# A change to a kernel

A Trainium2 kernel in Tile for eight cores. Each change is traced through the code before it is run; then its result is given, and at the end why.

## The inputs

From the reference program:

~~~python
kernel_name = 'mk_adaln_ffn_d2_seqx_r4_01d0be'
~~~

The reference program's inputs, by name, type and shape, before any split over the cores:

~~~text
x: bfloat16 [16, 256, 256]
cond_1024: bfloat16 [16, 256]
L0_cond_W: bfloat16 [256, 512]
L0_cond_b: bfloat16 [256]
L0_cond_alpha: bfloat16 [256]
L0_ffn_gate_w: bfloat16 [256, 8]
L0_ffn_gate_b: bfloat16 [8]
L0_ffn_w1: bfloat16 [8, 256, 1024]
L0_ffn_b1: bfloat16 [8, 1024]
L0_ffn_w2: bfloat16 [8, 1024, 256]
L0_ffn_b2: bfloat16 [8, 256]
L1_cond_router_w: bfloat16 [8, 256]
L1_cond_router_t_w: bfloat16 [8, 256]
L1_cond_router_bias: bfloat16 [8]
L1_cond_sw1: bfloat16 [512, 256]
L1_cond_sw3: bfloat16 [512, 256]
L1_cond_sw2: bfloat16 [256, 512]
L1_cond_rw1: bfloat16 [8, 128, 256]
L1_cond_rw2: bfloat16 [8, 256, 128]
L1_ffn_w1: bfloat16 [1024, 256]
L1_ffn_b1: bfloat16 [1024]
L1_ffn_w2: bfloat16 [256, 1024]
L1_ffn_b2: bfloat16 [256]
~~~

## The kernel

This version passes the check below. Parts that the changes do not touch are left out, as marked.

~~~python
import concourse.bass as bass
import concourse.tile as tile
from concourse import mybir
from concourse.masks import make_identity
from concourse.libnrt import PhysicalAddress, get_dma_mask_from_physical, logical_to_physical_core_id
BF = mybir.dt.bfloat16
F16 = mybir.dt.float16
F32 = mybir.dt.float32
U32 = mybir.dt.uint32
A = mybir.AluOpType
AF = mybir.ActivationFunctionType
AX = mybir.AxisListType
ET = mybir.EngineType
GROUP = [list(range(8))]
MAGIC = 12582912.0
D = 256
T = 256
NEWTON = 5
def input_shard_spec():
    s = ("core_a", "core_b", "hbm")
    return {"x": (s, None, None), "cond_1024": (s, None)}
def kernel(tc, ins, outs):
    nc = tc.nc
    with tc.sbuf_pool(name="const", bufs=1) as cp:
        K(tc, ins, outs[0], cp).run()
class K:
    def __init__(self, tc, ins, out, cp):
        self.tc, self.nc, self.ins, self.out = tc, tc.nc, ins, out
        self.cp = cp
        nc = tc.nc
        self.V, self.S, self.G, self.PE = nc.vector, nc.scalar, nc.gpsimd, nc.tensor
    def bank(self, shape, dt=F32, name="pt"):
        return self.ps.tile(shape, dt, name=name, tag="b", bufs=self.nb)
    def c(self, shape, dt, name):
        return self.cp.tile(shape, dt, name=name)
    def t(self, shape, dt, name):
        return self.tp.tile(shape, dt, name=name)
    def tc_tile(self, shape, dt, name):
        return self.tp.tile(shape, dt, name=name, bufs=1)
    def run(self):
        with self.tc.sbuf_pool(name="mw", bufs=1) as self.mw:
            self.load()
            self.nb = 2
            with self.tc.psum_pool(name="psh", bufs=1, reuse_waits="tile") as self.ps:
                self.head()
            with self.tc.psum_pool(name="psr", bufs=1, reuse_waits="tile") as self.prt:
                self.route_tiles()
                with self.tc.psum_pool(name="ps0", bufs=1, reuse_waits="tile") as self.ps, self.tc.sbuf_pool(name="rnnp", bufs=1) as self.tp:
                    self.rnn()
                self.nb = 6
                with self.tc.sbuf_pool(name="fall", bufs=1, reuse_waits="tile") as self.tp, self.tc.psum_pool(name="psf", bufs=1, reuse_waits="tile") as self.ps:
                    self.route0()
            with self.tc.sbuf_pool(name="moep", bufs=2, reuse_waits="tile") as self.tp, self.tc.psum_pool(name="ps1", bufs=1, reuse_waits="tile") as self.ps:
                with self.tc.manual_schedule(engines={ET.PE, ET.Activation, ET.DVE, ET.Pool, ET.SP}):
                    self.moe()
        with self.tc.sbuf_pool(name="late", bufs=1, reuse_waits="tile") as self.cp, self.tc.sbuf_pool(name="latet", bufs=3, reuse_waits="tile") as self.tp:
            self.land = self.c([128, 4, 8, D], BF, "land")
            self.pid = self.nc.partition_id()
            self.nb = 4
            with self.tc.psum_pool(name="ps2", bufs=1, reuse_waits="tile") as self.ps:
                with self.tc.manual_schedule(engines={ET.PE, ET.Activation, ET.DVE}):
                    self.cond1()
                    self.quant_x()
                    self.ffn1()
                self.store()
    def load(self):
        nc, ins, c = self.nc, self.ins, self.c
        sy, ac = nc.sync, nc.scalar
        mw = lambda shape, name: self.mw.tile(shape, BF, name=name)
        self.vec0 = c([128, 8], BF, "vec0")
        self.vec = c([90, 128], BF, "vec")
        flat = lambda nm: (ins[nm][:, :].flatten() if len(ins[nm].shape) == 2 else ins[nm][:]).rearrange("(n p) -> n p", p=128)
        col = lambda nm: (ins[nm][:, :].flatten() if len(ins[nm].shape) == 2 else ins[nm][:]).rearrange("(n p) -> p n", p=128)
        with nc.allow_non_contiguous_dma("a few hundred elements, one per partition"):
            sy.dma_start(self.vec0[:, 0:2], col("L0_cond_b"))
            self.brow = c([1, D], BF, "brow")
            ac.dma_start(self.brow[:], ins["L0_cond_b"][None, :])
            ac.dma_start(self.vec0[:, 2:4], col("L0_cond_alpha"))
            ac.dma_start(self.vec0[:, 4:8], col("cond_1024"))
        self.xT = c([128, 2, 512], BF, "xT")
        self.WT = c([128, 4, D], BF, "WT")
        xf = ins["x"][:, :, :].flatten_outer_dims()
        sy.dma_start_transpose(self.WT[:, 2:4], ins["L0_cond_W"][:, D:2 * D])
        sy.dma_start_transpose(self.xT[:, :, 0:T], xf[0:T, :])
        sy.dma_start_transpose(self.xT[:, :, T:2 * T], xf[T:2 * T, :])
        sy.dma_start_transpose(self.WT[:, 0:2], ins["L0_cond_W"][:, 0:D])
        self.ident = c([128, 128], BF, "ident")
        make_identity(nc, self.ident[:])
        r0 = 0
        for nm, n in [("L1_ffn_b1", 8), ("L1_ffn_b2", 2), ("L0_ffn_b1", 64), ("L0_ffn_b2", 16)]:
            nc.gpsimd.dma_start(self.vec[r0:r0 + n, :], flat(nm))
            r0 += n
        self.gw = c([128, 2, 8], BF, "gw")
        sy.dma_start(self.gw[:], ins["L0_ffn_gate_w"][:, :].rearrange("(k p) e -> p k e", p=128))
        self.gb_bc = c([128, 8], BF, "gb_bc")
        sy.dma_start(self.gb_bc[:], ins["L0_ffn_gate_b"][None, :].to_broadcast([128, 8]))
        self.w1s = mw([128, 8, 2, 1024], "w1s")
        self.w2s = mw([128, 8, 8, D], "w2s")
        self.f1 = mw([128, 8, D], "f1")
        self.f2 = mw([128, 2, 1024], "f2")
        for e in range(8):
            if e == 2:
                sy.dma_start(self.f1[:], ins["L1_ffn_w1"][:, :].rearrange("(o p) i -> p o i", p=128))
                sy.dma_start(self.f2[:], ins["L1_ffn_w2"][:, :].rearrange("(o p) i -> p o i", p=128))
            sy.dma_start(self.w1s[:, e], ins["L0_ffn_w1"][e].rearrange("(k p) f -> p k f", p=128))
            sy.dma_start(self.w2s[:, e], ins["L0_ffn_w2"][e].rearrange("(k p) f -> p k f", p=128))
        self.s13T = c([128, 2, 8, 128], BF, "s13T")
        self.s2T = c([128, 4, 2, 128], BF, "s2T")
        self.r1T = c([128, 2, 8, 128], BF, "r1T")
        self.r2T = c([128, 8, 2, 128], BF, "r2T")
        self.f1T = c([128, 8, 2, 128], BF, "f1T")
        self.f2T = c([128, 2, 8, 128], F16, "f2T")
        self.rb_bc = c([128, 8], BF, "rb_bc")
        sy.dma_start(self.rb_bc[:], ins["L1_cond_router_bias"][None, :].to_broadcast([128, 8]))
        self.fb2_bc = c([128, D], BF, "fb2_bc")
        sy.dma_start(self.fb2_bc[:], ins["L1_ffn_b2"][None, :].to_broadcast([128, D]))
        self.rw_tok = c([8, 2, D], BF, "rw_tok")
# ... lines 118 to 125 left out
    def head(self):
        c, V, S, G, PE, ident = self.c, self.V, self.S, self.G, self.PE, self.ident
        self.vecT = c([128, 98], F32, "vecT")
        act0 = c([128, 1], F32, "act0")
# ... lines 130 to 134 left out
        V.memset(self.ones1[:], 1.0)
        pw = self.bank([128, 512], F32, "pw")
        for i in range(9):
            PE.matmul(pw[:], wz[:, 0:128], wz[:], start=True, stop=True)
        self.ident16 = c([128, 128], F16, "ident16")
        V.tensor_copy(self.ident16[:], ident[:])
        self.nid16 = c([128, 128], F16, "nid16")
        V.tensor_scalar(self.nid16[:], ident[:], -1.0, None, op0=A.mult)
        V.tensor_copy(self.vecT[:, 0:8], self.vec0[:])
        vecT = self.vecT
# ... lines 145 to 161 left out
        for s in range(2):
            V.tensor_scalar(self.xc[:, :, s * T:(s + 1) * T], self.xT[:, :, s * T:(s + 1) * T], 6e4, -6e4, op0=A.min, op1=A.max)
        self.dal = c([128, 2, 128], F16, "dal")
        self.dle = c([128, 2, 128], F16, "dle")
        for k in range(2):
            G.tensor_scalar(self.dle[:, k, :], ident[:], self.leak[:, k:k + 1], 0.0, op0=A.mult, op1=A.add)
        for k in range(2):
            G.tensor_scalar(self.dal[:, k, :], ident[:], self.nalpha[:, k:k + 1], 0.0, op0=A.mult, op1=A.add)
        self.Wh16 = c([128, 2, D], F16, "Wh16")
        G.tensor_copy(self.Wh16[:], self.WT[:, 0:2, :])
    def late_consts(self):
        c, V, G, PE, ident = self.c, self.V, self.G, self.PE, self.ident
        self.gw16 = c([128, 2, 8], F16, "gw16")
        G.tensor_copy(self.gw16[:], self.gw[:])
        self.iota8 = c([128, 8], F32, "iota8")
        G.iota(self.iota8[:], pattern=[[1, 8]], base=0, channel_multiplier=0, allow_small_or_imprecise_dtypes=True)
        self.sel8 = c([8, 8, 128], BF, "sel8")
        G.tensor_copy(self.sel8[:], ident[:8, :8].unsqueeze(2).to_broadcast([8, 8, 128]))
        self.ones = c([128, 128], F32, "ones")
        G.memset(self.ones[:], 1.0)
# ... lines 182 to 185 left out
        self.sel16 = c([8, 8, 128], F16, "sel16")
        G.tensor_copy(self.sel16[:], ident[:8, :8].unsqueeze(2).to_broadcast([8, 8, 128]))
        self.iota512 = c([128, 512], F16, "iota512")
        G.iota(self.iota512[:], pattern=[[1, 512]], base=1, channel_multiplier=0, allow_small_or_imprecise_dtypes=True)
        self.iotap = c([128, 8], F32, "iotap")
        G.iota(self.iotap[:], pattern=[[128, 8]], base=1, channel_multiplier=1, allow_small_or_imprecise_dtypes=True)
        self.ones_r = c([1, 128], F32, "ones_r")
        G.memset(self.ones_r[:], 1.0)
        self.identf = c([128, 128], F32, "identf")
        G.tensor_copy(self.identf[:], ident[:])
    def gates(self, s, pg, P):
        PE = self.PE
        for k in range(2):
            ks = slice(k * 128, (k + 1) * 128)
            for j in range(2):
                PE.matmul(pg[:, k, :], self.WT[:, 2 + j, ks], self.xT[:, j, s * T:(s + 1) * T], start=j == 0, stop=P is None and j == 1)
            if P is not None:
                for j in range(2):
                    PE.matmul(pg[:, k, :], self.Wh16[:, j, ks], P[:, j, 1:1 + T], start=False, stop=j == 1)
    def rnn(self):
        V, S, G, PE, t = self.V, self.S, self.G, self.PE, self.t
# ... lines 207 to 209 left out
        LAST = 4
        un = []
        K2 = range(2)
        one = lambda nm: self.ps.tile([128, T], F32, name=nm, tag=nm, bufs=1)
        prs = [one(f"pr{k}") for k in K2]
        pres = [one(f"pe{k}") for k in K2]
        for s in range(2):
# ... lines 217 to 221 left out
            z["pg"] = [one(f"pg{k}") if s else self.prt.tile([128, 512], F32, name=f"pg0{k}", tag=("psr", "ptk")[k], bufs=1) for k in K2]
# ... lines 223 to 225 left out
            un.append(z)
        def xpart(s):
            z = un[s]
            for k in K2:
                PE.matmul(z["pg"][k][:, 0:T], self.brow[:, k * 128:(k + 1) * 128], self.ones1[:], start=True, stop=False, skip_group_check=True)
        def zpart(s, it=0):
            z = un[s]
            for k in K2:
                ks = slice(k * 128, (k + 1) * 128)
                for j in K2:
                    PE.matmul(z["pg"][k][:, 0:T], self.WT[:, 2 + j, ks], self.xT[:, j, s * T:(s + 1) * T], start=it == LAST and j == 0, stop=j == 1, skip_group_check=True)
        def hpart(s, it, js):
            z = un[s]
            src = z["H"] if it in (1, LAST) else z["d"]
            if it:
                for j in js:
                    for k in K2:
                        PE.matmul(z["pg"][k][:, 0:T], self.Wh16[:, j, k * 128:(k + 1) * 128], src[:, j, 1:1 + T], start=False, stop=j == 1, skip_group_check=True)
        def sig(s, it, k):
            z = un[s]
            S.activation(z["g"][:, k, :], z["pg"][k][:, 0:T], AF.Sigmoid, bias=self.b0[:, k:k + 1] if it == LAST else 0.0)
        def mulu(s, it, k):
            z = un[s]
            V.tensor_tensor(z["u"][:, k, :], z["g"][:, k, :], z["x"][:, k, :], A.mult)
            if it == 0:
                V.tensor_tensor(z["u"][:, k, 0:1], z["u"][:, k, 0:1], self.lc[:, s, k:k + 1], A.add)
        def pre(s, it, k):
            z = un[s]
            if not it:
                return
            P = z["H"][:, k, 1:1 + T]
            if it < 3:
                PE.matmul(z["pe"][k][:], self.dle[:, k, :], P, start=True, stop=False)
            else:
                PE.matmul(z["pe"][k][:], id16[:], P, start=True, stop=False)
                PE.matmul(z["pe"][k][:], self.dal[:, k, :], P, start=False, stop=False)
            PE.matmul(z["pe"][k][:], id16[:], z["u"][:, k, :], start=False, stop=True)
        def tanh(s, it, k):
            z = un[s]
            dst = z["HT"] if it == LAST else z["f"]
            S.activation(dst[:, k, :], z["pe"][k][:] if it else z["u"][:, k, :], AF.Tanh)
        def sq(s, it, k):
            z = un[s]
            if it < 3 and k:
                S.activation(z["q"][:, k, :], z["f"][:, k, :], AF.Square)
            elif it < 3:
                V.tensor_tensor(z["q"][:, k, :], z["f"][:, k, :], z["f"][:, k, :], A.mult)
        def mm(s, it):
            z = un[s]
            if it == 3:
                G.tensor_tensor(z["m"][:], z["J"][:], z["H"][:, :, 1:1 + T], A.mult)
        def rpart(s, it, k):
            z = un[s]
            if not it:
                return
            PE.matmul(z["pr"][k][:], nid16[:], z["m"][:, k, :] if it == 3 else z["H"][:, k, 2:2 + T], start=True, stop=False)
            PE.matmul(z["pr"][k][:], id16[:], (z["HT"] if it == LAST else z["f"])[:, k, :], start=False, stop=True)
        def jac(s, it, k):
            z = un[s]
            if it < 3:
                a, b = (self.kleak[:, 2 + k:3 + k], self.kleak[:, k:k + 1]) if it == 0 else (self.nleak[:, k:k + 1], self.leak[:, k:k + 1])
                (G if k and it else V).tensor_scalar(z["J"][:, k, :], z["q"][:, k, :], a, b, op0=A.mult, op1=A.add)
        def scan(s, it, k):
            z = un[s]
            if it == 0:
                V.tensor_tensor_scan(z["H"][:, k, 2:2 + T], z["J"][:, k, :], z["f"][:, k, :], 0.0, op0=A.mult, op1=A.add)
            elif it < 3:
                V.tensor_tensor_scan(z["d"][:, k, 2:2 + T], z["J"][:, k, :], z["pr"][k][:], 0.0, op0=A.mult, op1=A.add)
            else:
                V.tensor_tensor_scan(z["H"][:, k, 2:2 + T], z["J"][:, k, :], z["pr"][k][:], self.vecT[:, 4 + 2 * s + k:5 + 2 * s + k], op0=A.mult, op1=A.add)
        def add(s, it, k):
            z = un[s]
            if it in (1, 2):
                G.tensor_tensor(z["H"][:, k, 2:2 + T], z["H"][:, k, 2:2 + T], z["d"][:, k, 2:2 + T], A.add)
# ... lines 300 to 327 left out
        with self.tc.manual_schedule(engines={ET.PE, ET.Activation, ET.DVE, ET.Pool}):
            xpart(0)
            xpart(1)
            zpart(0)
            zpart(1)
            for i in range(6):
                PE.matmul(prs[0][:], self.wz[:, 0:128], self.xT[:, 0, T:2 * T], start=True, stop=True)
            for s in K2:
                for k in K2:
# ... lines 337 to 349 left out
            self.psr = self.prt.tile([128, 512], F32, name="psr", tag="psr", bufs=1)
            f = (1, LAST)
            def tail_warm(n):
                for i in range(n):
                    PE.matmul(pres[i % 2][:], self.wz[:, 0:128], self.wz[:, 0:T], start=True, stop=True)
            hpart(*f, (1,))
            self.route_logits(0)
# ... lines 357 to 375 left out
            tail_warm(4)
            self.route_mask(1, True)
            self.route_counts()
            self.route_tok(1)
            tail_warm(8)
    def slow_rnn(self):
        V, S, G, PE, t, tc = self.V, self.S, self.G, self.PE, self.tc_tile, self.tc
        H = [t([128, 2, 258], F16, f"sH{s}") for s in range(2)]
        g, u, f, q, d = (t([128, 2, T], F16, f"s{n}") for n in "gufqd")
        J = t([128, 2, T], F16, "sJ")
# ... lines 386 to 388 left out
        def sweep(s, out):
            pg = self.bank([128, 2, T], F32, "spg")
            pre = self.bank([128, 2, T], F32, "spre")
            self.gates(s, pg, H[s])
            for k in range(2):
                S.activation(g[:, k, :], pg[:, k, :], AF.Sigmoid, bias=self.b0[:, k:k + 1])
            V.tensor_tensor(u[:], g[:], self.xc[:, :, s * T:(s + 1) * T], A.mult)
            for k in range(2):
                V.scalar_tensor_tensor(pre[:, k, :], H[s][:, k, 1:1 + T], self.leak[:, k:k + 1], u[:, k, :], op0=A.mult, op1=A.add)
            S.activation(out, pre[:], AF.Tanh)
        with tc.For_i(0, T):
            for s in range(2):
                sweep(s, f[:])
                V.tensor_tensor(q[:], f[:], f[:], A.mult)
                V.tensor_tensor(u[:], f[:], H[s][:, :, 2:2 + T], A.subtract)
                for k in range(2):
                    V.tensor_scalar(J[:, k, :], q[:, k, :], self.nleak[:, k:k + 1], self.leak[:, k:k + 1], op0=A.mult, op1=A.add)
                    V.tensor_tensor_scan(d[:, k, :], J[:, k, :], u[:, k, :], 0.0, op0=A.mult, op1=A.add)
                V.tensor_tensor(H[s][:, :, 2:2 + T], H[s][:, :, 2:2 + T], d[:], A.add)
                V.tensor_scalar(H[s][:, :, 2:2 + T], H[s][:, :, 2:2 + T], 1.0, -1.0, op0=A.min, op1=A.max)
        for s in range(2):
            sweep(s, self.HT[:, :, s * T:(s + 1) * T])
    def absmax(self, i):
        V = self.V
        if i == 0:
            c = self.c
            self.sw1 = c([128, 8], F32, "sw1")
            self.sw2 = c([128, 2], F32, "sw2")
            self.am2 = c([128, 2, 4], F32, "am2")
        if i < 4:
            V.tensor_reduce(self.sw1[:, i * 2:i * 2 + 2], self.f1[:, i * 2:i * 2 + 2], AX.X, A.max, apply_absolute_value=True)
        else:
            i -= 4
            V.tensor_reduce(self.am2[:, i // 2, (i % 2) * 2:(i % 2) * 2 + 2], self.f2[:, i // 2, (i % 2) * 512:(i % 2) * 512 + 512].rearrange("p (a b) -> p a b", a=2), AX.X, A.max, apply_absolute_value=True)
    def scales(self, w):
        V, c = self.V, self.c
        if w == 0:
            self.isw = c([128, 10], F32, "isw")
            sw, isw = self.sw1, self.isw[:, 0:8]
        else:
            V.tensor_reduce(self.sw2[:], self.am2[:], AX.X, A.max)
            sw, isw = self.sw2, self.isw[:, 8:10]
        V.tensor_scalar(sw[:], sw[:], 1e-8, 1.0 / 127.0, op0=A.max, op1=A.mult)
        V.reciprocal(isw, sw[:])
    def quantise(self, i):
        G, isw = self.G, self.isw
        if i == 0:
            self.q1 = self.mw.tile([128, 8, D], BF, name="q1")
            self.q2w = self.mw.tile([128, 2, 1024], F16, name="q2w")
        q1, q2w = self.q1, self.q2w
        qt = self.t([128, 512], F32, "qt")
        if i < 4:
            for j in range(2):
                o = i * 2 + j
                G.tensor_scalar(qt[:, j * D:(j + 1) * D], self.f1[:, o, :], isw[:, o:o + 1], MAGIC, op0=A.mult, op1=A.add)
            G.tensor_scalar(q1[:, i * 2:i * 2 + 2, :].rearrange("p a b -> p (a b)"), qt[:], -MAGIC, 1.0, op0=A.add, op1=A.mult)
        else:
            o = i - 4
            sl = (slice(None), o // 2, slice((o % 2) * 512, (o % 2) * 512 + 512))
            G.tensor_scalar(qt[:], self.f2[sl], isw[:, 8 + o // 2:9 + o // 2], MAGIC, op0=A.mult, op1=A.add)
            G.tensor_scalar(q2w[sl], qt[:], -MAGIC, 1.0, op0=A.add, op1=A.mult)
            if o == 3:
                self.nc.sync.dma_start_transpose(self.f1T[:].rearrange("p a b c -> p (a b) c"), q1[:].rearrange("p a b -> p (a b)"))
                self.nc.sync.dma_start_transpose(self.f2T[:].rearrange("p a b c -> p (a b) c"), q2w[:].rearrange("p a b -> p (a b)"))
    def prep(self):
        c, S, G, PE, ident = self.c, self.S, self.G, self.PE, self.ident
        self.rwT = c([128, 2, 2, 8], BF, "rwT")
        pr = self.bank([128, 4, 8], BF)
        for j in range(2):
            for k in range(2):
                PE.transpose(pr[:, j * 2 + k, :], self.rw_tok[:, j, k * 128:(k + 1) * 128], ident[:8, :8])
        S.copy(self.rwT[:].rearrange("p j k e -> p (j k) e"), pr[:])
        self.condbc = c([128, 4, 128], BF, "condbc")
        G.tensor_copy(self.condbc[:], self.condb[:].rearrange("p s c -> p (s c)").unsqueeze(2).to_broadcast([128, 4, 128]))
    def diagonals(self):
        G, c = self.G, self.c
        self.dg = c([128, 2, 2, 128], F32, "dgs")
        for j in range(2):
            for k in range(2):
                src = self.isw[:, 8 + k:9 + k] if j else self.sw2[:, k:k + 1]
                G.tensor_scalar(self.dg[:, j, k, :], self.identf[:], src, 0.0, op0=A.mult, op1=A.add)
        self.b1s = c([128, 8], F32, "b1s")
        G.tensor_tensor(self.b1s[:], self.vecT[:, 8:16], self.isw[:, 0:8], A.mult)
    def out_scales(self):
        c, S, G, PE = self.c, self.S, self.G, self.PE
        self.swb = c([128, 2, D], F32, "swb")
        pw = self.bank([128, 2, D])
        for j in range(2):
            for k in range(2):
                PE.matmul(pw[:, j, k * 128:(k + 1) * 128], self.ones[:], self.dg[:, j, k, :], start=True, stop=True)
        S.copy(self.swb[:], pw[:])
        self.b2r = c([128, D], F32, "b2r")
        G.tensor_tensor(self.b2r[:], self.swb[:, 1], self.fb2_bc[:], A.mult)
    def top2_tiles(self, tag):
        c = self.c
        return c([128, 4, 8], F32, tag + "mx"), c([128, 4, 8], U32, tag + "ix"), c([128, 4, 8], F32, tag + "ixf"), c([128, 2, 4, 8], F32, tag + "oh")
    def top2(self, scores, tiles):
        V = self.V
        mx, ix, ixf, oh = tiles
        for t in range(4):
            V.max(mx[:, t, :], scores[:, t, :])
        for t in range(4):
            V.max_index(ix[:, t, :], mx[:, t, :], scores[:, t, :])
        V.tensor_copy(ixf[:], ix[:])
        for j in range(2):
            V.tensor_tensor(oh[:, j], self.iota8[:].unsqueeze(1).to_broadcast([128, 4, 8]), ixf[:, :, j:j + 1].to_broadcast([128, 4, 8]), A.is_equal)
        return oh
    def route_tiles(self):
        c = self.c
        self.Htok = c([128, 4, 2, 128], BF, "Htok")
        self.lg = c([128, 4, 8], F32, "lg")
        self.mx = c([128, 4, 8], F32, "amx")
        self.ix = c([128, 4, 8], U32, "aix")
        self.oh = c([128, 2, 4, 8], F32, "aoh")
        self.m = c([128, 4, 8], BF, "m")
        self.rk1 = c([128, 4, 8], F32, "rk1")
        self.okr = c([128, 4], BF, "okr")
        self.ii = c([128, 17], mybir.dt.int32, "ii")
        self.slot_tiles = c([128, 8], F32, "off"), c([128, 4, 8], F32, "pslot"), c([128, 2, 4, 8], F32, "pj"), c([128, 8], F32, "pos")
        self.pos16 = c([128, 8], F16, "pos16")
        self.V.memset(self.slot_tiles[0][:], 0.0)
    def logit_bank(self, s):
        return self.psr[:, s * 64:s * 64 + 16].rearrange("p (t e) -> p t e", t=2)
    def route_logits(self, s):
        pl = self.logit_bank(s)
        for t in range(2):
            for k in range(2):
                self.PE.matmul(pl[:, t, :], self.HT[:, k, (2 * s + t) * 128:(2 * s + t + 1) * 128], self.gw16[:, k, :], start=k == 0, stop=k == 1)
    def route_max(self, s):
        V = self.V
        ts = slice(2 * s, 2 * s + 2)
        V.tensor_tensor(self.lg[:, ts], self.logit_bank(s), self.gb_bc[:].unsqueeze(1).to_broadcast([128, 2, 8]), A.add)
        for t in range(2 * s, 2 * s + 2):
            V.max(self.mx[:, t, :], self.lg[:, t, :])
        for t in range(2 * s, 2 * s + 2):
            V.max_index(self.ix[:, t, :], self.mx[:, t, :], self.lg[:, t, :])
    def converged(self):
        ok = self.okr
        self.V.tensor_scalar(ok[:], self.res[:], 1e-4, None, op0=A.is_le)
        for j in range(4):
            self.PE.matmul(self.psr[:, 448:449], self.onesb[:], ok[:, j:j + 1], start=j == 0, stop=j == 3)
    def route_tok(self, s):
        ts = slice(2 * s, 2 * s + 2)
        pt = self.prt.tile([128, 2, 2, 128], F16, name=f"ptk{s}", tag="ptk", bufs=1)
        for t in range(2):
            for k in range(2):
                tt = s * 2 + t
                self.PE.transpose(pt[:, t, k, :], self.HT[:, k, tt * 128:(tt + 1) * 128], self.ident16[:])
        self.S.copy(self.Htok[:, ts], pt[:])
    def route_mask(self, s, vote=False):
        V = self.V
        ts = slice(2 * s, 2 * s + 2)
        for j in range(2):
            V.tensor_tensor(self.oh[:, j, ts], self.iota8[:].unsqueeze(1).to_broadcast([128, 2, 8]), self.ix[:, ts, j:j + 1].to_broadcast([128, 2, 8]), A.is_equal)
        if vote:
            self.converged()
        V.tensor_tensor(self.m[:, ts], self.oh[:, 0, ts], self.oh[:, 1, ts], A.add)
    def route_counts(self):
        V, PE, m = self.V, self.PE, self.m
        pr = self.psr[:, 256:288].rearrange("p (t e) -> p t e", t=4)
        pc = self.psr[:, 384:392]
        PE.matmul(pr, self.upper[:], m[:], start=True, stop=False, skip_group_check=True)
        for t in range(3):
            PE.matmul(pr[:, t + 1:4, :], self.onesb[:], m[:, t, :].unsqueeze(1).to_broadcast([128, 3 - t, 8]), start=False, stop=t == 2, skip_group_check=True)
        for t in range(4):
            PE.matmul(pc, self.onesb[:], m[:, t, :], start=t == 0, stop=t == 3)
# ... lines 555 to 560 left out
    def route0(self):
        V, S, G, PE, c, nc = self.V, self.S, self.G, self.PE, self.c, self.nc
        _, v = nc.values_load_multi_w_load_instructions(self.ii[0:1, 0:17], min_val=0, max_val=1024, skip_runtime_bounds_check_because="counts of 512 tokens, in order, and of 512 votes")
        with self.tc.If(v[16] < 512):
            self.slow_rnn()
            for s in range(2):
# ... lines 567 to 573 left out
    def slots(self):
        V = self.V
        off, pslot, pj, pos = self.slot_tiles
        V.tensor_tensor(pslot[:], self.rk1[:], off[:].unsqueeze(1).to_broadcast([128, 4, 8]), A.add)
        V.tensor_tensor(pj[:], self.oh[:], pslot[:].unsqueeze(1).to_broadcast([128, 2, 4, 8]), A.mult)
        V.tensor_reduce(pos[:], pj[:].rearrange("p j t e -> p (j t) e"), AX.X, A.add)
        V.tensor_copy(self.pos16[:], pos[:])
    def positions(self):
        S, PE, c = self.S, self.PE, self.c
        pp = self.bank([8, 128], F16)
        PE.transpose(pp[:], self.pos16[:], self.ident16[:])
        self.posT = c([8, 128], F16, "posT")
        S.copy(self.posT[:], pp[:])
    def positions2(self):
        S, PE, c, posT = self.S, self.PE, self.c, self.posT
        self.posbc = c([128, 2, 512], F16, "posbc")
        for j in range(2):
            pb = self.bank([128, 512])
            for t in range(4):
                PE.matmul(pb[:, t * 128:(t + 1) * 128], self.sel16[:, j * 4 + t, :], posT[:], start=True, stop=True)
            S.copy(self.posbc[:, j, :], pb[:])
    def moe(self):
        nc, V, S, G, PE, c = self.nc, self.V, self.S, self.G, self.PE, self.c
        self.x1b = c([128, 2, 512], BF, "x1b")
        yT = [self.tc_tile([128, 1536], BF, f"yT{k}") for k in range(2)]
        py = [self.ps.tile([128, 512], F32, name=f"py{k}", tag=f"y{k}", bufs=1) for k in range(2)]
        OHT = self.OHT = c([128, 8, 512], BF, "OHT")
# ... lines 601 to 603 left out
        E = [dict() for _ in range(8)]
# ... lines 605 to 609 left out
        def width(e, nm):
            eng = {"p": PE, "a": S, "v": V}[nm]
            r = eng.shape_register(e % 4)
            eng.move_shape([r], [[(1, self.cv[e])]])
            E[e][nm] = r
        def dy(e, ap, nm):
            if nm not in E[e]:
                width(e, nm)
            return ap.shape_from_register(E[e][nm])
        def onehot(e, ts):
            if ts[0] == 0:
                E[e]["OH"] = self.t([128, 4, 512], BF, "OH")
            for t in ts:
                V.tensor_scalar(dy(e, E[e]["OH"][:, t, :], "v"), dy(e, self.iota512[:], "v"), self.rk1[:, t, e:e + 1], None, op0=A.is_equal)
        def gather(e):
            xs = E[e]["xs"] = self.t([128, 2, 512], BF, "xs")
            for k in range(2):
                px = self.bank([128, 512])
                for t in range(4):
                    PE.matmul(dy(e, px[:], "p"), self.Htok[:, t, k, :], dy(e, E[e]["OH"][:, t, :], "p"), start=t == 0, stop=t == 3)
                if k and e < 2:
                    S.activation(dy(e, xs[:, k, :], "a"), dy(e, px[:], "a"), AF.Copy)
                else:
                    V.tensor_copy(dy(e, xs[:, k, :], "v"), dy(e, px[:], "v"))
        def up(e, f):
            if f == 0:
                E[e]["h1"] = self.t([128, 8, 512], BF, "h1")
            h1, xs = E[e]["h1"], E[e]["xs"]
            ph = self.bank([128, 512])
            for k in range(2):
                PE.matmul(dy(e, ph[:], "p"), self.w1s[:, e, k, f * 128:(f + 1) * 128], dy(e, xs[:, k, :], "p"), start=k == 0, stop=k == 1)
            bcol = self.vecT[:, 18 + e * 8 + f:19 + e * 8 + f]
            if f not in ((3, 7) if e >= 2 else (4,) if e else ()):
                S.activation(dy(e, h1[:, f, :], "a"), dy(e, ph[:], "a"), AF.Relu, bias=bcol)
            else:
                V.tensor_scalar(dy(e, h1[:, f, :], "v"), dy(e, ph[:], "v"), bcol, 0.0, op0=A.add, op1=A.max)
        def down(e, k):
            for f in range(8):
                PE.matmul(dy(e, py[k][:], "p"), self.w2s[:, e, f, k * 128:(k + 1) * 128], dy(e, E[e]["h1"][:, f, :], "p"), start=f == 0, stop=f == 7)
            bcol, dst = self.vecT[:, 82 + e * 2 + k:83 + e * 2 + k], yT[k][:, bass.ds(self.ov[e], 512)]
            if e < 5:
                ye = yes[k][e % 2]
                if k:
                    V.tensor_scalar(dy(e, ye[:], "v"), dy(e, py[k][:], "v"), bcol, None, op0=A.add)
                else:
                    S.activation(dy(e, ye[:], "a"), dy(e, py[k][:], "a"), AF.Identity, bias=bcol)
                nc.sync.dma_start(dst, ye[:])
            elif k:
                V.tensor_scalar(dst, py[k][:], bcol, None, op0=A.add)
            else:
                S.activation(dst, py[k][:], AF.Identity, bias=bcol)
        def oht(b):
            V.tensor_scalar(OHT[:, b, :], self.posbc[:, 0, :], self.iotap[:, b:b + 1], None, op0=A.is_equal)
            V.tensor_scalar(o2[:, b, :], self.posbc[:, 1, :], self.iotap[:, b:b + 1], None, op0=A.is_equal)
            G.tensor_tensor(OHT[:, b, :], OHT[:, b, :], o2[:, b, :], A.add)
        for k in range(2):
            PE.matmul(py[k][:], self.wz[:, 0:128], self.wz[:], start=True, stop=True)
        onehot(0, range(4))
        gather(0)
        pv = self.bank([128, 90], BF)
        PE.transpose(pv[:], self.vec[:], self.ident[:90, :90])
        S.copy(self.vecT[:, 8:98], pv[:])
        onehot(1, range(4))
        chores = {(0, 5): ((self.slots,),), (2, 5): ((oht, 0),), (2, 7): ((oht, 1),), (3, 5): ((oht, 2),), (3, 7): ((oht, 3),),
                  (4, 5): ((oht, 4),), (4, 7): ((oht, 5),), (5, 5): ((oht, 6),), (5, 7): ((oht, 7),)}
        def chore(e, f):
            for fn, *args in chores.get((e, f), ()):
                fn(*args)
        for e in range(8):
            for f in range(8):
                up(e, f)
                if f == 1 and e < 6:
                    onehot(e + 2, range(4))
                if f == 3:
                    if e < 7:
                        gather(e + 1)
                    if e:
                        down(e - 1, 0)
                if (e, f) == (1, 4):
                    self.positions()
                if (e, f) == (2, 1):
                    self.positions2()
                if f in (1, 5):
                    chore(e, f)
            if e:
                down(e - 1, 1)
            chore(e, 7)
            if e == 5:
                self.prep()
        down(7, 0)
        down(7, 1)
        pa = [[self.bank([128, 256]) for k in range(2)] for h in range(2)]
        for h in range(2):
            for k in range(2):
                PE.matmul(pa[h][k][:], self.ident[:], self.xT[:, k, h * 256:h * 256 + 256], start=True, stop=False)
        for k in range(2):
            for h in range(2):
                pt = self.bank([128, 4, 128], BF)
                for i in range(4):
                    b = h * 4 + i
                    PE.transpose(pt[:, i, :], yT[k][:, b * 128:(b + 1) * 128], self.ident[:])
                (V.tensor_copy if h else S.copy)(ysl[:, h * 4:h * 4 + 4, k, :], pt[:])
        for h in range(2):
            hs = slice(h * 256, h * 256 + 256)
            for k in range(2):
                for b in range(8):
                    PE.matmul(pa[h][k][:], ysl[:, b, k, :], OHT[:, b, hs], start=False, stop=b == 7)
                S.copy(self.x1b[:, k, hs], pa[h][k][:])
        for w in range(2):
            for i in range(4):
                self.absmax(4 * w + i)
            self.scales(w)
            for i in range(4):
                self.quantise(4 * w + i)
        self.diagonals()
    def logits1(self, ts):
        PE, pl = self.PE, self.pl
        for t in ts:
            for k in range(2):
                PE.matmul(pl[:, t, :], self.condbc[:, (t // 2) * 2 + k, :], self.rwT[:, 1, k, :], start=k == 0, stop=False)
            for k in range(2):
                PE.matmul(pl[:, t, :], self.x1b[:, k, t * 128:(t + 1) * 128], self.rwT[:, 0, k, :], start=False, stop=k == 1)
    def route1(self):
        V, S, PE, c = self.V, self.S, self.PE, self.c
        pl = self.pl
        sg = c([128, 4, 8], F32, "sg")
        S.activation(sg[:], pl[:], AF.Tanh, scale=0.5)
        V.tensor_scalar(sg[:], sg[:], 0.5, 0.5, op0=A.mult, op1=A.add)
        sel = c([128, 4, 8], F32, "sel")
        V.tensor_tensor(sel[:], sg[:], self.rb_bc[:].unsqueeze(1).to_broadcast([128, 4, 8]), A.add)
        oh = self.top2(sel, self.top2_tiles("b"))
        m = c([128, 4, 8], F32, "m1")
        V.tensor_tensor(m[:], oh[:, 0], oh[:, 1], A.add)
        ss = c([128, 4, 8], F32, "ss")
        V.tensor_tensor(ss[:], sg[:], m[:], A.mult)
        den = c([128, 4], F32, "den")
        V.tensor_reduce(den[:], ss[:], AX.X, A.add)
        ok = c([128, 4], F32, "ok")
        V.tensor_scalar(ok[:], den[:], 1e-9, None, op0=A.is_gt)
        rec = c([128, 4], F32, "rec")
        V.tensor_scalar(rec[:], den[:], 1e-9, None, op0=A.add)
        half = c([128, 4], F32, "half")
        V.tensor_scalar(half[:], ok[:], -0.5, 0.5, op0=A.mult, op1=A.add)
        V.reciprocal(rec[:], rec[:])
        V.tensor_tensor(rec[:], rec[:], ok[:], A.mult)
        bc = lambda a: a[:].unsqueeze(2).to_broadcast([128, 4, 8])
        V.tensor_tensor(m[:], m[:], bc(half), A.mult)
        V.tensor_tensor(ss[:], ss[:], bc(rec), A.mult)
        self.cb = c([128, 4, 8], BF, "cb")
        V.tensor_tensor(self.cb[:], ss[:], m[:], A.add)
    def spread(self):
        PE = self.PE
        pm = self.ps.tile([8, 512], BF, name="pm", tag="y0", bufs=1)
        for t in range(4):
            PE.transpose(pm[:, t * 128:(t + 1) * 128], self.cb[:, t, :], self.ident[:])
        cT = self.c([8, 512], BF, "cT")
        self.V.tensor_copy(cT[:], pm[:])
        self.wb = self.c([128, 8, 512], BF, "wb")
        nc = self.nc
        dr = nc.dram_tensor("cTd", [8, 512], BF)
        nc.sync.dma_start(dr[:, :], cT[:])
        for j in range(0, 8, 2):
            nc.sync.dma_start(self.wb[:, j:j + 2, :].rearrange("p a b -> p (a b)"), dr[j:j + 2, :].flatten()[None, :].to_broadcast([128, 1024]))
    def warm(self, n):
        pw = self.bank([128, 512])
        for i in range(n):
            self.PE.matmul(pw[:], self.wz[:, 0:128], self.wz[:], start=True, stop=True)
    def step_size(self, mine, tag, floor, before, after):
        V, PE, c, tc = self.V, self.PE, self.c, self.tc
        ev = c([128, 9], F32, tag + "ev")
        self.G.memset(ev[:, 8:9], floor)
        land = ev[:, 0:8].unsqueeze(2)
        with tc.collective(replica_groups=GROUP, shared_outs=[land], sems=1) as cc:
            inc = cc.remote_dma_broadcast_einops(land, mine, remote_sem=cc.sems[0], repeat="R p f -> S p R f")
            later = before()
            cc.wait_inc(cc.sems[0], inc, acquire=[land])
        mx = c([128, 1], F32, tag + "mx")
        V.tensor_reduce(mx[:], ev[:], AX.X, A.max)
        dg = c([128, 128], F32, tag + "dg")
        V.tensor_scalar(dg[:], self.identf[:], mx[:], 1.0 / 255.0, op0=A.mult, op1=A.mult)
        p = self.ps.tile([128, 128], F32, name=tag + "p", tag="m", bufs=2)
        PE.matmul(p[:], self.ones[:], dg[:], start=True, stop=True)
        later = after(later)
        g = c([128, 2], F32, tag + "g")
        V.tensor_reduce(g[:, 0:1], p[:], AX.X, A.max)
        V.reciprocal(g[:, 1:2], g[:, 0:1])
        return g, later
    def rounded(self, dst, src, scale, bias, act, n):
        V, S = self.V, self.S
        h = self.t([128, 512], F16, "h16")
        if act:
            S.activation(h[:], src, AF.Identity, scale=scale, bias=bias)
        else:
            V.tensor_scalar(h[:], src, scale, bias, op0=A.mult, op1=A.add)
        V.tensor_scalar(dst, h[:], 1024.0, 1024.0, op0=A.max, op1=A.subtract)
    def cond1(self):
        V, S, PE, c, t = self.V, self.S, self.PE, self.c, self.t
        x1b = self.x1b
        HS = c([128, 12, 512], BF, "HS")
        gl = c([128, 8, 512], BF, "gl")
        self.k1024 = c([128, 1], F32, "k1024")
        self.G.memset(self.k1024[:], 1024.0)
        self.kmagic = c([128, 1], F32, "kmagic")
        self.G.memset(self.kmagic[:], MAGIC)
        self.ones16 = c([128, 128], F16, "ones16")
        self.G.memset(self.ones16[:], 1.0)
        mx2 = c([128, 2], F32, "mx2")
        self.pl = self.bank([128, 4, 8])
        self.logits1((0, 1))
        first = [self.ps.tile([128, 512], F32, name=f"pf{j}", tag="m", bufs=2) for j in range(2)]
        for h in range(2):
            hs = slice(h * 256, h * 256 + 256)
            for j in range(2):
                for k in range(2):
                    PE.matmul(first[j][:, hs], self.r1T[:, k, j, :], x1b[:, k, hs], start=k == 0, stop=k == 1)
            if h == 0:
                self.logits1((2, 3))
        self.route1()
        order = [8, 9, 10, 11, 0, 1, 2, 3, 4, 5, 6, 7]
        def acc(i, k):
            j = order[i]
            lhsT = self.r2T[:, j, k, :] if j < 8 else self.s2T[:, j - 8, k, :]
            PE.matmul(pys[k][:], lhsT, HS[:, j, :], start=i == 0, stop=i == 11)
        for j in range(8):
            pA = first[j] if j < 2 else self.bank([128, 512])
            for k in range(2 if j >= 2 else 0):
                PE.matmul(pA[:], self.r1T[:, k, j, :], x1b[:, k, :], start=k == 0, stop=k == 1)
            S.activation(gl[:, j, :], pA[:], AF.Gelu)
        pys = [self.ps.tile([128, 512], F32, name=f"py{k}", tag=f"y{k}", bufs=1) for k in range(2)]
        for j in range(4):
            pA = self.ps.tile([128, 512], F32, name="pA", tag="m", bufs=2)
            pB = self.bank([128, 512])
            for k in range(2):
                PE.matmul(pA[:], self.s13T[:, k, j, :], x1b[:, k, :], start=k == 0, stop=k == 1)
            for k in range(2):
                PE.matmul(pB[:], self.s13T[:, k, 4 + j, :], x1b[:, k, :], start=k == 0, stop=k == 1)
            a = self.t([128, 512], BF, f"act{j}")
            S.activation(a[:], pA[:], AF.Silu)
            if j == 0:
                self.spread()
            V.tensor_tensor(HS[:, 8 + j, :], pB[:], a[:], A.mult)
            if j >= 2:
                for k in range(2):
                    acc(j - 2, k)
        for j in range(8):
            V.tensor_tensor(HS[:, j, :], gl[:, j, :], self.wb[:, j, :], A.mult)
        for i in range(2, 8):
            for k in range(2):
                acc(i, k)
        for k in range(2):
            for i in range(8, 12):
                acc(i, k)
            V.tensor_reduce(mx2[:, k:k + 1], pys[k][:], AX.X, A.max)
        mx1 = c([128, 1], F32, "mx1")
        V.tensor_reduce(mx1[:], mx2[:], AX.X, A.max)
        self.mx1, self.pys = mx1, pys
        self.x1s = c([128, 4, D], F32, "x1s")
    def quant_x(self):
        V, S, PE, c, t = self.V, self.S, self.PE, self.c, self.t
        def before():
            self.out_scales()
            return self.tokens(0)
        def after(px):
            self.x1scale(0, px)
            px = self.tokens(1)
            self.warm(3)
            return px
        self.c0, px = self.step_size(self.mx1[:], "ga", 3e-8, before, after)
        self.qx = c([128, 2, 512], BF, "qx")
        for k in range(2):
            self.rounded(self.qx[:, k, :], self.pys[k][:], self.c0[:, 1:2], self.k1024[:] if k else 1024.0, k == 1, k)
        S.copy(self.x1s[:, 1], px[:])
        self.G.tensor_tensor(self.x1s[:, 1], self.x1s[:, 1], self.swb[:, 1], A.mult)
    def tokens(self, i):
        PE = self.PE
        px = self.bank([128, D])
        tt = slice(i * 128, (i + 1) * 128)
        for k in range(2):
            PE.matmul(px[:, k * 128:(k + 1) * 128], self.xT[:, k, tt], self.ident[:], start=k == 0, stop=False, skip_group_check=True)
        for b in range(8):
            PE.matmul(px[:], self.OHT[:, b, tt], self.ysl[:, b].rearrange("p k d -> p (k d)"), start=False, stop=b == 7, skip_group_check=True)
        return px
    def x1scale(self, i, px):
        self.V.tensor_tensor(self.x1s[:, i], px[:], self.swb[:, 1], A.mult)
    def ffn1(self):
        V, S, G, PE, c, t = self.V, self.S, self.G, self.PE, self.c, self.t
        hs = c([128, 8, 512], F32, "hs")
        h16 = c([128, 8, 512], F16, "hh")
        hm = c([128, 8], F32, "hm")
        c1 = c([128, 8], F32, "c1")
        rb1 = c([128, 8], F32, "rb1")
        G.tensor_scalar(c1[:], self.sw1[:], self.c0[:, 0:1], 1.0 / 3.0, op0=A.mult, op1=A.mult)
        G.tensor_scalar(rb1[:], self.b1s[:], self.c0[:, 1:2], 3.0, op0=A.mult, op1=A.mult)
        G.tensor_scalar(rb1[:], rb1[:], MAGIC, MAGIC, op0=A.add, op1=A.subtract)
        G.tensor_tensor(rb1[:], rb1[:], c1[:], A.mult)
        for o in range(8):
            p = self.bank([128, 512]) if o < 4 else self.ps.tile([128, 512], F32, name=f"ph{o}", tag="m", bufs=2) if o < 6 else self.ps.tile([128, 512], F32, name=f"ph{o}", tag=f"y{o - 6}", bufs=1)
            for k in range(2):
                PE.matmul(p[:], self.f1T[:, o, k, :], self.qx[:, k, :], start=k == 0, stop=k == 1)
            V.tensor_reduce(hm[:, o:o + 1], p[:], AX.X, A.max)
            S.activation(hs[:, o, :], p[:], AF.Relu, scale=c1[:, o:o + 1], bias=rb1[:, o:o + 1])
        V.tensor_tensor(hm[:], hm[:], c1[:], A.mult)
        V.tensor_tensor(hm[:], hm[:], rb1[:], A.add)
        mx2 = c([128, 1], F32, "mxh")
        V.tensor_reduce(mx2[:], hm[:], AX.X, A.max)
        mc = c([128, D], F32, "mc")
        def before():
            px = [self.tokens(i) for i in (2, 3)]
            self.x1scale(2, px[0])
            pc = self.bank([128, D])
            for j in range(8):
                PE.matmul(pc[:], self.ones16[:], self.f2T[:, :, j, :], start=j == 0, stop=j == 7)
            S.activation(mc[:], pc[:], AF.Identity, scale=1024.0, bias=self.kmagic[:])
            return px[1]
        def after(px):
            self.x1scale(3, px)
            self.warm(4)
        s2c, _ = self.step_size(mx2[:], "gb", 1e-8, before, after)
        bb = c([128, D], F32, "bb")
        G.tensor_scalar(bb[:], self.b2r[:], s2c[:, 1:2], MAGIC, op0=A.mult, op1=A.add)
        po = [self.bank([128, D]) for i in range(4)]
        def quant(cs):
            V.tensor_scalar(h16[:, 4:8, cs], hs[:, 4:8, cs], s2c[:, 1:2], 1024.0, op0=A.mult, op1=A.add)
            S.activation(h16[:, 0:4, cs], hs[:, 0:4, cs], AF.Identity, scale=s2c[:, 1:2], bias=self.k1024[:])
        def down(i):
            for n, j in enumerate((4, 5, 6, 7, 0, 1, 2, 3)):
                PE.matmul(po[i][:], h16[:, j, i * 128:(i + 1) * 128], self.f2T[:, :, j, :], start=n == 0, stop=n == 7)
        def emit(i):
            tm = t([128, D], F32, "tmo")
            V.scalar_tensor_tensor(tm[:], po[i][:], s2c[:, 0:1], self.x1s[:, i], op0=A.mult, op1=A.add)
            V.tensor_tensor(self.land[:, i, 0], tm[:], self.swb[:, 0], A.mult)
        quant(slice(0, 128))
        quant(slice(128, 256))
        V.tensor_tensor(bb[:], bb[:], mc[:], A.subtract)
        V.tensor_scalar(bb[:], bb[:], s2c[:, 0:1], None, op0=A.mult)
        quant(slice(256, 512))
        for i in range(4):
            G.tensor_tensor(self.x1s[:, i], self.x1s[:, i], bb[:], A.add)
            down(i)
            emit(i)
    def store(self):
# ... lines 951 to 953 left out
        for h in range(3):
            nc.sync.dma_start(ov[:, 0, h, :], land[:, h, 0], cond=isroot)
        with tc.collective(replica_groups=GROUP, shared_outs=[land[:, h, 1:8] for h in range(4)], sems=4) as cc:
            for arm in tc.SwitchCoreId([ET.Pool]):
                me = arm.logical % 8
                root = arm.logical - me
                phys = logical_to_physical_core_id(root, arm.node_id_4, trn_type="TRN2")
                pa = PhysicalAddress.from_phys(phys, node_id=arm.node_id_4)
                if me:
                    for h in range(4):
                        cc.remote_dma(land[:, h, me], land[:, h, 0], remote_sem=cc.sems[h], pid=pa.pnc, routing_id=pa.rid,
                                      dma_engine_mask=get_dma_mask_from_physical(arm.pa.phys, phys))
                else:
                    cc.wait_entry_barrier(synchronizes=[land[:, h, 1:8] for h in range(4)])
# ... lines 968 to 973 left out
            for h in range(4):
                r0 = 1 if h < 3 else 0
                (nc.sync if h % 2 else nc.scalar).dma_start(ov[:, r0:, h, :], land[:, h, r0:], cond=isroot)
~~~

## The check

Each version is built for the chip and then run in the instruction-level simulator with its race detector on. The run must end, and the outputs must be finite and agree with the reference within bounds. A version can fail by a data race, a semaphore race, a deadlock, NaN or inf, wrong values, a read of memory that it has not written, or a refusal by the build. The simulator fills memory that was never written with NaN and refuses most reads of bytes that still belong to an earlier tile. Tile gives a tile its slot at its first write; tiles of one tag take their slots in the order in which the code first writes them, while other ready work may be reordered; a deadlock over slots is found when the kernel is built.

## Change 1, to the kernel above

~~~diff
--- before.py
+++ after.py
@@ -447,9 +447,6 @@
             sl = (slice(None), o // 2, slice((o % 2) * 512, (o % 2) * 512 + 512))
             G.tensor_scalar(qt[:], self.f2[sl], isw[:, 8 + o // 2:9 + o // 2], MAGIC, op0=A.mult, op1=A.add)
             G.tensor_scalar(q2w[sl], qt[:], -MAGIC, 1.0, op0=A.add, op1=A.mult)
-            if o == 3:
-                self.nc.sync.dma_start_transpose(self.f1T[:].rearrange("p a b c -> p (a b) c"), q1[:].rearrange("p a b -> p (a b)"))
-                self.nc.sync.dma_start_transpose(self.f2T[:].rearrange("p a b c -> p (a b) c"), q2w[:].rearrange("p a b -> p (a b)"))
     def prep(self):
         c, S, G, PE, ident = self.c, self.S, self.G, self.PE, self.ident
         self.rwT = c([128, 2, 2, 8], BF, "rwT")
@@ -698,11 +695,16 @@
                 self.prep()
         down(7, 0)
         down(7, 1)
-        pa = [[self.bank([128, 256]) for k in range(2)] for h in range(2)]
-        for h in range(2):
-            for k in range(2):
-                PE.matmul(pa[h][k][:], self.ident[:], self.xT[:, k, h * 256:h * 256 + 256], start=True, stop=False)
+        pa = [[self.bank([128, 256]) for k in range(2)], []]
+        def xpart(h, k):
+            PE.matmul(pa[h][k][:], self.ident[:], self.xT[:, k, h * 256:h * 256 + 256], start=True, stop=False)
         for k in range(2):
+            xpart(0, k)
+        for k in range(2):
+            if k:
+                for i in range(2):
+                    pa[1].append(self.ps.tile([128, 256], F32, name=f"pa1{i}", tag=f"y{i}", bufs=1))
+                    xpart(1, i)
             for h in range(2):
                 pt = self.bank([128, 4, 128], BF)
                 for i in range(4):
@@ -770,6 +772,8 @@
         nc.sync.dma_start(dr[:, :], cT[:])
         for j in range(0, 8, 2):
             nc.sync.dma_start(self.wb[:, j:j + 2, :].rearrange("p a b -> p (a b)"), dr[j:j + 2, :].flatten()[None, :].to_broadcast([128, 1024]))
+        for wT, q in ((self.f1T, self.q1), (self.f2T, self.q2w)):
+            nc.sync.dma_start_transpose(wT[:].rearrange("p a b c -> p (a b) c"), q[:].rearrange("p a b -> p (a b)"))
     def warm(self, n):
         pw = self.bank([128, 512])
         for i in range(n):
@@ -814,9 +818,9 @@
         self.ones16 = c([128, 128], F16, "ones16")
         self.G.memset(self.ones16[:], 1.0)
         mx2 = c([128, 2], F32, "mx2")
-        self.pl = self.bank([128, 4, 8])
+        self.pl = self.ps.tile([128, 4, 8], F32, name="pl", tag="y1", bufs=1)
+        first = [self.ps.tile([128, 512], F32, name=f"pf{j}", tag="m", bufs=2) for j in range(2)]
         self.logits1((0, 1))
-        first = [self.ps.tile([128, 512], F32, name=f"pf{j}", tag="m", bufs=2) for j in range(2)]
         for h in range(2):
             hs = slice(h * 256, h * 256 + 256)
             for j in range(2):
~~~

### Trace

1. Hunks in order.
 - Hunk 1 (`quantise`): removes the two `dma_start_transpose` calls that fill `f1T` and `f2T` from `q1` and `q2w`, at `o == 3`.
 - Hunk 2 (`moe` tail): `pa[0]` stays in tag `b`. `pa[1]` becomes two `ps.tile` calls on tags `y0` and `y1`, made and seeded at `k == 1`. The seed matmuls become `xpart(h, k)`.
 - Hunk 3 (`spread`): adds the two transposes after the `wb` broadcasts, reading `self.q1` and `self.q2w`.
 - Hunk 4 (`cond1`): `pl` moves from tag `b` to tag `y1`, and `first` is created before `logits1((0, 1))`.

2. PSUM in `ps1`. Six `b` banks plus `y0` and `y1` make 8. The old tail held four `pa` tiles in `b`, leaving two for `pt`. The new tail holds `pa[0][0]` and `pa[0][1]` in `b`, leaving four for `pt`. At k=0, h=0 and h=1 write two `pt` tiles; at k=1 two more are written. The total of six fits even with no slot returned.

3. Does `pa[1]` collide with `py`? The last `py` tiles are written by `down(7, 0)` and `down(7, 1)`. They are read by `S.activation(dst, py[k][:], ...)` and `V.tensor_scalar(dst, py[k][:], ...)`, both issued before `xpart(1, i)`. Neither read needs anything from `xpart`, so the slots come free. At k=0 the transposes of `yT[0]` precede the new first writes on PE and need only earlier work. There is no cycle.

4. Is `pa[1][k]` defined at each use? The two appends run at `k == 1`. The later `PE.matmul(pa[h][k][:], ysl[:, b, k, :], OHT[:, b, hs], start=False, ...)` runs after that loop. Each `pa` tile has its own bank, and its seed has `start=True`. The Trainium skill's PSUM page says `first_mm` clears bits in its own bank only, so no open group is disturbed. This closes.

5. PSUM in `ps2`. Four `b`, two `m`, `y0` and `y1` make 8. Tag `y1` is now first written by `pl`, then `pys[1]`, then `ph7`. Tag `y0` is written by `pm`, `pys[0]`, then `ph6`. `pl` is read last by `S.activation(sg[:], pl[:], AF.Tanh, scale=0.5)` in `route1`. `pys[1]` is first written by `acc(0, 1)` at j=2 of the later loop. PE reaches that after all of `logits1`, and ACT issues the `sg` read before the Gelus. The slot is returned without needing `pys`.

6. Do the four `logits1` groups in `pl` survive the early `first` matmuls? Those matmuls write the two `m` banks, not `y1`. Groups t=0,1 end before `logits1((2, 3))`; a later `start` clears bits and leaves their finished data in place. This closes. The earlier `first` tile calls write nothing by themselves, so that reordering changes no slot order within `m`.

7. The destinations of the transposes. `f1T` and `f2T` are created with `c` in `load`, while `self.cp` is the `const` pool, which stays open around the whole `run`. Readers are `PE.matmul(p[:], self.f1T[:, o, k, :], ...)` and `self.f2T[:, :, j, :]` in `ffn1`, both traced after `spread`. `spread` is called at `j == 0` in `cond1`, so the new writers come first. The shapes agree: `[128, 2048]` sources and `[128, 16, 128]` destinations, two-byte types, issued from SP. SP is an HWDGE issuer, as the Trainium skill's DMA page requires.

8. Transpose against other traffic. Both calls are on one SP stream, so the skill's two-stream corruption does not arise between them. The next remote data broadcast is the one in `step_size`, issued after `mx1` exists. Tile serializes transposes against remote-DMA sends on the same core. Receipts from another core are a hardware hang condition on the debugging page only when they close a cycle; the printed lines do not show such a cycle being certain. This stays a lesser concern.

9. The sources. Who owns the bytes of `q1` and `q2w` when `spread` runs? `self.q1 = self.mw.tile([128, 8, D], BF, name="q1")` and `self.q2w = self.mw.tile([128, 2, 1024], F16, name="q2w")` take slots in pool `mw`. The attributes exist, so Python finds the names. `mw` is opened by `with self.tc.sbuf_pool(name="mw", bufs=1) as self.mw:`, and that block ends after `self.moe()`.

10. `cond1` runs inside the next block, `with self.tc.sbuf_pool(name="late", ...) as self.cp, ... name="latet"`. `spread` therefore reads two tiles whose pool has been closed. In the version before, the readers sat in `quantise`, called from `moe`, inside the `mw` block; that order was sound.

11. Is the space reused? Printed `mw` tiles per partition: `w1s` 32 KiB, `w2s` 32 KiB, `f1` and `f2` 4 KiB each, `q1` and `q2w` 4 KiB each, 80 KiB in all. The printed large `late` tiles are `land` 16, `HS` 12, `gl` 8, `wb` 8, `x1s` 4, `hs` 16, `hh` 8, `swb` 2 and `qx` 2, or 76 KiB, with several 1 KiB tiles such as `cT`, `b2r`, `mc` and `bb`. `latet` adds three slots for each of six 1 KiB tags, 18 KiB. The late pools are nested where `mw` and `moep` were, so their span covers roughly the range that held `q1` and `q2w`.

12. Could the bytes nevertheless be intact? If places followed call order, `q1` and `q2w` would lie at about 72 to 80 KiB of the old span, near `hs`, `hh` or the start of `latet`. `hs` is written only after `f1T` is ready. The old values might then survive physically, and a release that counted every accessor might even order the overwrite after the transposes. The printed code does not fix the placement, so survival is not closed. What is certain is that the tiles are read after their pool was given back, with the new pools holding the area.

13. Could a slot deadlock be met first? That would need a late tile that overlaps `q1`, is written before the transposes, and blocks them. The transposes depend on `q1` and `q2w`, not on `HS`, `gl` or `wb` data, and SP is not in that block's manual engine list. No such cycle is forced.

14. Ranking. The PSUM moves close on steps 2 to 6, and the transpose destinations on step 7. The fault met first is the read of `self.q1` and `self.q2w` in `spread` after `mw` has ended. The forecast is a refused read of memory that belongs to other tiles by then. A build refusal, a race with the new owner, or a lucky pass through undisturbed bytes are the weaker alternatives.

Verdict before the run: it reads memory that it has not written, or goes out of bounds (chance of passing: 14 in 100).

### Result

The version passed the check.

## Why change 1 passed

A near version deadlocked:

~~~text
concourse.bass_interp.DeadlockException: Deadlock detected!
Tile pt_1778 (needed by I-1779, InstMatmult from kernel.py::840) is waiting for a slot of tag 'b' of pool 'ps2' (bufs=4); all of that tag's slots are held by pt_1762, pt_1766, pt_1770, pt_1774.
If the tiles on a line above must be live at the same time, raise bufs= for their tag or give some of them another tag.
Core 0, ins I-1666, BassTilePoolBoundary (release boundary of pool mw) from kernel.py::41 deadlocked waiting for instruction I-1809, InstDmaTransposeAnt from kernel.py::776 to complete in instruction I-1666
[cut]
~~~

From that version to this one:

~~~diff
--- before.py
+++ after.py
@@ -59,5 +59,5 @@
             self.nb = 4
             with self.tc.psum_pool(name="ps2", bufs=1, reuse_waits="tile") as self.ps:
-                with self.tc.manual_schedule(engines={ET.PE, ET.Activation, ET.DVE, ET.SP}):
+                with self.tc.manual_schedule(engines={ET.PE, ET.Activation, ET.DVE}):
                     self.cond1()
                     self.quant_x()
~~~

The fragile place is `spread`, where `dma_start_transpose` reads `self.q1` and `self.q2w`, tiles of `mw`, after that pool's `with` block has ended. Those reads are traced later, yet the memory is not handed on before they finish. The near version's message names `BassTilePoolBoundary (release boundary of pool mw)` waiting for an `InstDmaTransposeAnt`: the release waits for accessors traced after the block closed. That rule comes from the message.

What keeps the order feasible is `manual_schedule(engines={ET.PE, ET.Activation, ET.DVE})`. SP is absent, so the scheduler may place the transposes ahead of SP instructions traced earlier, such as the `wb` loads, whose data needs late-pool tiles like `cT`. With `ET.SP` listed, SP keeps code order. Likely cycle: the transposes queue behind SP's `cT`/`wb` traffic, that traffic needs space behind the `mw` boundary, and the boundary needs the transposes. The message prints only the boundary-to-transpose link; the rest is cut. The full `b` tag it also lists is likely a consequence, since line 840 is the `r1T` matmul into `pA`, and the `gl` writes (the Gelus) that free those banks may wait on the same boundary.

The PSUM moves hold: `pa[1]` follows the last `py` reads, and `pl` is read by `sg` before `pys[1]` is needed.

On a chip. No chip run of this version is shown, and a pass in the simulator leaves that open.

The trace in hindsight. Step 10 is true of the Python block, but the end of step 12, and step 14 after it, draw a false conclusion from it: "tiles are read after their pool was given back" equates the Python block's end with the release. A late accessor was assumed not to delay it. Step 12 had raised exactly that alternative, yet then called the opposite certain. Both pools use Tile, whose releases depend on all accessors, and `land` in `late` could wait.

Step 13 is right: no cycle is forced, and its remark that SP is outside the manual list is the deciding fact. It did not follow the `mw` boundary or the SP predecessors `cT` and `wb`, which would have shown why that fact matters.

In step 11 the large `late` list sums to 76 KiB as stated, and `latet` has six printed 1 KiB tags (`h16`, `act0` to `act3`, `tmo`), so 18 KiB stands. Step 12's placement at 72 to 80 KiB assumed allocation in call order, which is not shown. Step 5's order on `y1` stands.

To carry over. When a read of a tile moves past the end of its pool's block, check that the pool's release waits for it, then whether that late reader can be issued before work that itself needs the released space, given which engines are held to code order.
